# A change to a kernel

A Trainium2 kernel in raw Bass. Each change is traced through the code before it is run; then its result is given, and at the end why.

## The inputs

From the reference program:

~~~python
kernel_name = 'mk_prb_d2_jaxref_r8_0aa1d8'
~~~

The reference program's inputs, by name, type and shape:

~~~text
L0_attn_hidden_states: float32 [4, 1024, 256]
L0_attn_attention_mask: int32 [2, 512]
L0_attn_ln_g: float32 [256]
L0_attn_ln_b: float32 [256]
L0_attn_Wq: float32 [256, 256]
L0_attn_bq: float32 [256]
L0_attn_Wqa: float32 [256, 256]
L0_attn_bqa: float32 [256]
L0_attn_Wk: float32 [256, 256]
L0_attn_bk: float32 [256]
L0_attn_Wka: float32 [256, 256]
L0_attn_bka: float32 [256]
L0_attn_Wv: float32 [256, 256]
L0_attn_bv: float32 [256]
L0_ffn_lut: float32 [16]
L0_ffn_gate_idx: int32 [688, 256]
L0_ffn_up_idx: int32 [688, 256]
L0_ffn_down_idx: int32 [256, 688]
L1_attn_w_qkv: float32 [768, 256]
L1_attn_b_qkv: float32 [768]
L1_attn_w_o: float32 [256, 256]
L1_attn_b_o: float32 [256]
L1_ffn_gate_weight: float32 [8, 256]
L1_ffn_gate_w: float32 [8, 176, 256]
L1_ffn_up_w: float32 [8, 176, 256]
L1_ffn_down_w: float32 [8, 256, 176]
L1_ffn_sh_gate_w: float32 [352, 256]
L1_ffn_sh_up_w: float32 [352, 256]
L1_ffn_sh_down_w: float32 [256, 352]
~~~

## The kernel

This version passes the check below. Parts that the changes do not touch are left out, as marked.

~~~python
from contextlib import ExitStack
import concourse.bass as bass
from concourse import mybir
F32 = mybir.dt.float32
F32R = mybir.dt.float32r
BF16 = mybir.dt.bfloat16
I32 = mybir.dt.int32
ALU = mybir.AluOpType
ACT = mybir.ActivationFunctionType
AX = mybir.AxisListType
P = 128
B, S, D = 4, 1024, 256
# ... lines 13 to 16 left out
NT = B * S // P
# ... lines 18 to 27 left out
H, HD = 16, D // 16
# ... lines 29 to 33 left out
PART = 3
VW = 32
LANE = 32
def wait(eng, sem, value):
    if not isinstance(value, int) or value > 0:
        eng.wait_ge(sem, value)
# ... lines 40 to 65 left out
def build(nc, a, out, stop_after=None):
    with ExitStack() as whole:
        def persistent(name, shape, dt, ctx=whole):
            return ctx.enter_context(nc.sbuf_tensor(name, shape, dt))
        def sem(name):
            return whole.enter_context(nc.semaphore(name))
# ... lines 72 to 78 left out
        pair = persistent("stat_work", [P, 4, NT], F32)
# ... lines 80 to 91 left out
        if stop_after in (0, 1):
            block = whole.enter_context(nc.Block())
            @block.sync
            def _(sp):
                sp.dma_start(out.rearrange("b (n p) d -> p (b n) d", p=P), x_sb[:]).then_inc(stored, 16)
                sp.wait_ge(stored, 16)
def prepare_and_run_layer0(nc, a, scope, sem, x_sb, ident, mean, var, rstd, shift, stat_raw, eps_col, x_loaded):
    def sb(name, shape, dt, ctx=scope):
        return ctx.enter_context(nc.sbuf_tensor(name, shape, dt))
# ... lines 101 to 113 left out
    with ExitStack() as ctx:
# ... lines 115 to 140 left out
        def _(sp):
# ... lines 142 to 150 left out
        def _(act):
# ... lines 152 to 170 left out
        def _(pool):
# ... lines 172 to 177 left out
        def _(dve):
# ... lines 179 to 226 left out
        def _(pe):
            pe.wait_ge(w_loaded, 5 * 16)
            pe.wait_ge(small_loaded, 8 * 16)
            for i in (WQ, WK, WV):
                for c in range(KD):
                    for k in range(KD):
                        ins = pe.matmul(pb_bias[:, i * KD + c:i * KD + c + 1], w_raw[:, i, k, c * P:(c + 1) * P],
# ... lines 234 to 249 left out
def run_layer0(nc, scope, sem, x_sb, ident, rstd, shift, rstd_h, shift_h, ones, bias, w_hi, w_lo, f_hi, f_lo,
               gate_up, down):
    def sb(name, shape, dt=F32):
        return scope.enter_context(nc.sbuf_tensor(name, shape, dt))
# ... lines 254 to 260 left out
    ps = scope.enter_context(nc.psum_tensor("ps0", [P, 8, 512], F32))
# ... lines 262 to 280 left out
    def _(pe):
        def transposes(m, first=False):
            for t in range(2 * KD):
# ... lines 284 to 287 left out
                for j in range(TT):
                    ins = pe.transpose(ring[:, t, j * P:(j + 1) * P], tok[:, j, k * P:(k + 1) * P], ident[:])
                ins.then_inc(xt_ps, 1)
        def projection(i, first, hi, lo):
            for c in range(KD):
                for k in range(KD):
                    o = slice(c * P, (c + 1) * P)
                    ins = split3(pe, proj[:, c, :], w_hi[:, i, k, o], w_lo[:, i, k, o], hi[:, first + k, :],
                                 lo[:, first + k, :], k == 0, k == KD - 1)
                ins.then_inc(proj_ps, 1)
        def gate_and_up(n, c):
# ... lines 299 to 302 left out
            for w in range(2):
                for k in range(KD):
                    ins = split3(pe, ring[0:F0C[c], r + w, :], gate_up(f_hi, w, k, c), gate_up(f_lo, w, k, c),
                                 xt_hi[:, k, :], xt_lo[:, k, :], k == 0, k == KD - 1)
                ins.then_inc(gu_ps, 1)
        def down_chunk(n, c):
# ... lines 309 to 312 left out
            for j in range(TT):
# ... lines 314 to 319 left out
                ins = pe.matmul(acc[:, j, :], hid_hi[f, c % 2, t], down(f_lo, c), start=False, stop=False,
# ... lines 321 to 323 left out
        def body(n, u, last):
            wait(pe, xt_hi_ok, n * 4 + 4)
            wait(pe, xt_lo_ok, n * 4 + 4)
            wait(pe, attn_ok, n * KD)
            projection(WQ, KD, xt_hi, xt_lo)
            gate_and_up(n, 0)
            gate_and_up(n, 1)
            wait(pe, chi_ok, n * 2 * KD + KD)
            wait(pe, clo_ok, n * 2 * KD + KD)
            projection(WQA, 0, c_hi, c_lo)
            gate_and_up(n, 2)
            wait(pe, exp_ok, n * 2 * KD + KD)
            projection(WK, KD, xt_hi, xt_lo)
            down_chunk(n, 0)
            gate_and_up(n, 3)
            down_chunk(n, 1)
            gate_and_up(n, 4)
            down_chunk(n, 2)
            wait(pe, chi_ok, n * 2 * KD + 2 * KD)
            wait(pe, clo_ok, n * 2 * KD + 2 * KD)
            projection(WKA, 0, c_hi, c_lo)
            gate_and_up(n, 5)
            down_chunk(n, 3)
            wait(pe, exp_ok, n * 2 * KD + 2 * KD)
            projection(WV, KD, xt_hi, xt_lo)
            if not last:
                transposes(n + 1)
            down_chunk(n, 4)
            down_chunk(n, 5)
            wait(pe, attn_ok, n * KD + KD)
            for j in range(TT):
                for k in range(KD):
                    ins = pe.matmul(acc[:, j, k * P:(k + 1) * P], mixed[:, k, j * P:(j + 1) * P], ident[:],
                                    start=False, stop=(k == KD - 1 and j % 2 == 1), skip_group_check=True)
                if j % 2:
                    ins.then_inc(acc_ps, 1)
        steps(pe, body)
    @block.scalar
    def _(act):
# ... lines 363 to 368 left out
        def transposed(m):
            for t in range(2 * KD):
                wait(act, xt_ps, m * 4 + t + 1)
                act.activation(xt_hi[:, t, :], ring[:, t, :], ACT.Copy).then_inc(xt_hi_ok, 1)
# ... lines 373 to 378 left out
        def hidden_high(n, c):
# ... lines 380 to 383 left out
            act.activation(hid_hi[f, c % 2, :], hid[f, c % 2, :], ACT.Copy).then_inc(hid_hi_ok, 1)
        def exponentials(n, which, i):
            for c in range(KD):
                wait(act, proj_ps, n * 5 * KD + (3 * KD if which else KD) + c + 1)
                act.activation(e_sb[:, c, :], proj[:, c, :], ACT.Exp, scale=SCALE0,
                               bias=bias[:, i, c:c + 1]).then_inc(exp_ok, 1)
        twice_normalised(0)
        transposed(0)
        def body(n, u, last):
            for c in range(KD):
                wait(act, proj_ps, n * 5 * KD + c + 1)
                act.activation(q_sb[:, c, :], proj[:, c, :], ACT.Identity, bias=bias[:, WQ, c:c + 1]).then_inc(q_ok, 1)
            if not last:
                twice_normalised(n + 1)
            silu_of(n, 0)
            silu_of(n, 1)
            hidden_high(n, 0)
            hidden_high(n, 1)
            exponentials(n, 0, WQA)
            silu_of(n, 2)
            hidden_high(n, 2)
            silu_of(n, 3)
            silu_of(n, 4)
            hidden_high(n, 3)
            for c in range(KD):
                wait(act, mixed_ok, n * KD + c + 1)
                act.activation(c_hi[:, c, :], mixed[:, c, :], ACT.Copy).then_inc(chi_ok, 1)
            hidden_high(n, 4)
            exponentials(n, 1, WKA)
            silu_of(n, 5)
            hidden_high(n, 5)
            if not last:
                transposed(n + 1)
        steps(act, body)
    @block.gpsimd
    def _(pool):
        def hidden_low(n, c):
            wait(pool, hid_hi_ok, n * C0 + c + 1)
            f = slice(0, F0C[c])
            pool.tensor_tensor(hid_lo[f, c % 2, :], hid[f, c % 2, :], hid_hi[f, c % 2, :],
                               ALU.subtract).then_inc(hid_lo_ok, 1)
        def body(n, u, last):
            hidden_low(n, 0)
            hidden_low(n, 1)
            for c in range(KD):
                wait(pool, exp_ok, n * 2 * KD + c + 1)
                pool.tensor_tensor(q_sb[:, c, :], q_sb[:, c, :], e_sb[:, c, :], ALU.mult).then_inc(times_ok, 1)
            hidden_low(n, 2)
            hidden_low(n, 3)
            hidden_low(n, 4)
            for c in range(KD):
                wait(pool, exp_ok, n * 2 * KD + KD + c + 1)
                pool.tensor_tensor(q_sb[:, c, :], mixed[:, c, :], e_sb[:, c, :], ALU.mult).then_inc(times_ok, 1)
            hidden_low(n, 5)
        steps(pool, body)
    @block.vector
    def _(dve):
# ... lines 441 to 446 left out
        def transposed_low(m):
            for t in range(2 * KD):
                wait(dve, xt_hi_ok, m * 4 + t + 1)
                dve.tensor_tensor(xt_lo[:, t, :], ring[:, t, :], xt_hi[:, t, :], ALU.subtract).then_inc(xt_lo_ok, 1)
# ... lines 451 to 477 left out
        def body(n, u, last):
# ... lines 479 to 481 left out
            for c in range(KD):
                wait(dve, chi_ok, n * 2 * KD + c + 1)
                dve.tensor_tensor(c_lo[:, c, :], q_sb[:, c, :], c_hi[:, c, :], ALU.subtract).then_inc(clo_ok, 1)
# ... lines 485 to 500 left out
            for c in range(KD):
                wait(dve, chi_ok, n * 2 * KD + KD + c + 1)
                dve.tensor_tensor(c_lo[:, c, :], mixed[:, c, :], c_hi[:, c, :], ALU.subtract).then_inc(clo_ok, 1)
# ... lines 504 to 541 left out
def load_layer1(nc, a, ctx, sem, x_sb, mean, var, rstd, shift, stat_raw, eps_col, gu_hi, gu_lo, dn_hi, dn_lo, qkv_hi,
# ... lines 543 to 550 left out
        sem(n) for n in names.split())
# ... lines 552 to 557 left out
    def _(sp):
        sp.dma_start(qkv[:], a["w_qkv"].rearrange("(k p) o -> p k o", p=P)).then_inc(qkv_loaded, 16)
        sp.dma_start(rt[:], a["router"].rearrange("(k p) o -> p k o", p=P)).then_inc(qkv_loaded, 16)
        for w, (routed_w, shared_w) in enumerate((("gate_w", "sh_gate"), ("up_w", "sh_up"))):
            for k in range(KD):
# ... lines 563 to 565 left out
                sp.dma_start(gu[:, w, k, shared], a[shared_w][rows, :]).then_inc(gu_loaded, 16)
    @block.scalar
    def _(act):
# ... lines 569 to 579 left out
        act.activation(qkv_hi[:], qkv[:], ACT.Copy).then_inc(hi_ok, 1)
        act.activation(rt_hi[:], rt[:], ACT.Copy).then_inc(hi_ok, 1)
        wait(act, gu_loaded, 8 * 16)
        for w in range(2):
            for k in range(KD):
                act.activation(gu_hi[:, w, k, :], gu[:, w, k, :], ACT.Copy).then_inc(hi_ok, 1)
        wait(act, dn_loaded, (1 + C1 - CX) * 16)
        for h in range(2):
            c = slice(h * C1 // 2, (h + 1) * C1 // 2)
            act.activation(dn_hi[:, c, :], dn[:, c, :], ACT.Copy).then_inc(hi_ok, 1)
# ... lines 590 to 593 left out
    def _(pool):
# ... lines 595 to 612 left out
        pool.tensor_tensor(gu_lo[:, 1, 1, :], gu[:, 1, 1, :], gu_hi[:, 1, 1, :], ALU.subtract).then_inc(lo_pool, 1)
        wait(pool, hi_ok, 8)
        c = slice(C1 // 2, C1)
        pool.tensor_tensor(dn_lo[:, c, :], dn[:, c, :], dn_hi[:, c, :], ALU.subtract).then_inc(lo_pool, 1)
        wait(pool, lo_pool, 2)
    @block.vector
    def _(dve):
        stats_of(dve)
        wait(dve, hi_ok, 1)
        dve.tensor_tensor(qkv_lo[:], qkv[:], qkv_hi[:], ALU.subtract).then_inc(lo_dve, 1)
        wait(dve, hi_ok, 2)
        dve.tensor_tensor(rt_lo[:], rt[:], rt_hi[:], ALU.subtract).then_inc(lo_dve, 1)
        for i, (w, k) in enumerate(((0, 0), (0, 1), (1, 0))):
            wait(dve, hi_ok, 3 + i)
            dve.tensor_tensor(gu_lo[:, w, k, :], gu[:, w, k, :], gu_hi[:, w, k, :], ALU.subtract).then_inc(lo_dve, 1)
        wait(dve, hi_ok, 7)
        c = slice(0, C1 // 2)
        dve.tensor_tensor(dn_lo[:, c, :], dn[:, c, :], dn_hi[:, c, :], ALU.subtract).then_inc(lo_dve, 1)
# ... lines 631 to 637 left out
def layer1_steps(nc, scope, sem, x_sb, ident, rstd, shift, scratch, gu_hi, gu_lo, dn_hi, dn_lo, qkv_hi, qkv_lo,
                 rt_hi, rt_lo, expert_of, before8, before4, w_parts, bv_row, bo_row, qk_bias):
    def sb(name, shape, dt=F32):
        return scope.enter_context(nc.sbuf_tensor(name, shape, dt, side="right"))
# ... lines 642 to 655 left out
    ps = scope.enter_context(nc.psum_tensor("ps1", [P, 8, 512], F32))
# ... lines 657 to 663 left out
    (xtok, xt_ps, xt_hi_ok, xt_lo_ok, logits_ok, route, exp_ok, w_ready, turned_ps, w_turned_ok, qk_ps, part1, rest_ok, part2,
     part3, v_ps, v_ok, gu_ps, silu_ok, prod_ok, spread_ps, weighted_ok, hid_hi_ok, hid_lo_ok, down_ok,
     x2_ok, out_ok, ones_ok, ident_bf_ok) = (sem(n) for n in names)
# ... lines 667 to 671 left out
    def steps(eng, body):
# ... lines 673 to 676 left out
        body(NB - 1, (NB - 1) % 2, True)
# ... lines 678 to 684 left out
    def _(pe):
        def transposes(m, k):
# ... lines 687 to 692 left out
            for j in range(TT):
                ins = pe.transpose(misc[:, j * P:(j + 1) * P], x_tok[:, j, k * P:(k + 1) * P], ident[:])
            ins.then_inc(xt_ps, 1)
        def router(m, par):
            wait(pe, xt_hi_ok, m * KD + KD)
            wait(pe, xt_lo_ok, m * KD + KD)
            for j in range(TT):
                t = slice(j * P, (j + 1) * P)
                for k in range(KD):
# ... lines 702 to 705 left out
                    ins = pe.matmul(logits[:, j, :], xt_hi[:, par, k, t], rt_lo[:, k, :], start=False,
                                    stop=(k == KD - 1), skip_group_check=True)
            ins.then_inc(logits_ok, 1)
        def gate_and_up(n, par, i):
# ... lines 710 to 713 left out
            elif i == 1:
# ... lines 715 to 718 left out
            for w in range(2):
                for k in range(KD):
                    ins = split3(pe, ring[0:F1C[c], r + w, :], gu_hi[:, w, k, f], gu_lo[:, w, k, f],
                                 xt_hi[:, par, k, :], xt_lo[:, par, k, :], k == 0, k == KD - 1)
                ins.then_inc(gu_ps, 1)
# ... lines 724 to 728 left out
        def down_chunk(n, i):
# ... lines 730 to 735 left out
            for j in range(TT):
# ... lines 737 to 741 left out
                ins = pe.matmul(acc[:, j, :], hid_hi[f, i % 2, t], dn_lo[f, c, :], start=False, stop=(i == C1 - 1),
                                skip_group_check=True)
            ins.then_inc(down_ok, 1)
# ... lines 745 to 748 left out
        def body(n, par, last):
            wait(pe, silu_ok, n * C1)
            wait(pe, prod_ok, n * C1)
            for c in range(NQK):
                o = slice(c * P, (c + 1) * P)
                for k in range(KD):
                    ins = split3(pe, ring[:, c, :], qkv_hi[:, k, o], qkv_lo[:, k, o], xt_hi[:, par, k, :],
                                 xt_lo[:, par, k, :], k == 0, k == KD - 1)
                ins.then_inc(qk_ps, 1)
            for h in range(2):
                wait(pe, rest_ok, n * NQK + h + 1)
                o = slice(2 * D, 3 * D)
                for jj in range(2):
                    j = 2 * h + jj
                    t, dst = slice(j * P, (j + 1) * P), ring[:, h, jj * D:(jj + 1) * D]
                    for k in range(KD):
                        pe.matmul(dst, xt_hi[:, par, k, t], qkv_hi[:, k, o], start=(jj == 0 and k == 0), stop=False,
                                  skip_group_check=True)
                        pe.matmul(dst, xt_lo[:, par, k, t], qkv_hi[:, k, o], start=False, stop=False,
                                  skip_group_check=True)
                        ins = pe.matmul(dst, xt_hi[:, par, k, t], qkv_lo[:, k, o], start=False, stop=(k == KD - 1),
                                        skip_group_check=True)
                ins.then_inc(v_ps, 1)
            for i in range(C1):
                gate_and_up(n, par, i)
                if i == C1 - CX:
                    wait(pe, w_ready, n + 1)
                    for j in range(TT):
                        ins = pe.transpose(turned[:, j * P:(j + 1) * P], w_parts[:, j, :], ident_bf[:])
                    ins.then_inc(turned_ps, 1)
                if i >= 2:
                    down_chunk(n, i - 2)
                if ORDER1[i] < CX:
                    spread_weights(n, ORDER1[i])
                if i in TURN_AT and not last:
                    transposes(n + 1, TURN_AT.index(i))
            down_chunk(n, C1 - 2)
            if not last:
                router(n + 1, 1 - par)
            down_chunk(n, C1 - 1)
        steps(pe, body)
    @block.scalar
    def _(act):
        def transposed(m, par, k):
            wait(act, xt_ps, m * KD + k + 1)
            act.activation(xt_hi[:, par, k, :], misc, ACT.Copy).then_inc(xt_hi_ok, 1)
# ... lines 795 to 798 left out
        def second_part(n, c):
            wait(act, rest_ok, n * NQK + c + 1)
            act.activation(parts[:, c, 1, :], rest[:, c, :], ACT.Copy).then_inc(part2, 1)
# ... lines 802 to 811 left out
        def hidden_high(n, i):
# ... lines 813 to 818 left out
            act.activation(hid_hi[f, i % 2, :], hid[f, i % 2, :], ACT.Copy).then_inc(hid_hi_ok, 1)
        for k in range(KD):
            transposed(0, 0, k)
        def body(n, par, last):
            first_part(n, 0)
            first_part(n, 1)
            for c in range(2, NQK):
                second_part(n, c - 2)
                first_part(n, c)
            second_part(n, NQK - 2)
            second_part(n, NQK - 1)
            wait(act, route, n + 1)
            act.activation(score[:], logit[:], ACT.Exp).then_inc(exp_ok, 1)
            silu_of(n, 0)
            for i in range(1, C1):
                silu_of(n, i)
                hidden_high(n, i - 1)
                if i - 1 in TURN_AT and not last:
                    transposed(n + 1, 1 - par, TURN_AT.index(i - 1))
            hidden_high(n, C1 - 1)
        steps(act, body)
    @block.gpsimd
    def _(pool):
        pool.memset(v_sb[:], 0.0).then_inc(ones_ok, 1)
        wait(pool, ones_ok, 1)
        pool.memset(v_sb[:, :, :, HD:HD + 1], 1.0).then_inc(ones_ok, 1)
        wait(pool, ones_ok, 2)
        def hidden_low(n, i):
            wait(pool, hid_hi_ok, n * C1 + i + 1)
            f = slice(0, F1C[ORDER1[i]])
            pool.tensor_tensor(hid_lo[f, i % 2, :], hid[f, i % 2, :], hid_hi[f, i % 2, :],
                               ALU.subtract).then_inc(hid_lo_ok, 1)
        def body(n, par, last):
            for c in range(NQK):
                wait(pool, part2, n * NQK + c + 1)
                pool.tensor_tensor(parts[:, c, 2, :], rest[:, c, :], parts[:, c, 1, :],
                                   ALU.subtract).then_inc(part3, 1)
            for i in range(C1):
                hidden_low(n, i)
            for h in range(TT // 2):
                wait(pool, x2_ok, n * 2 + h + 1)
                t = bass.ds(n * TT + 2 * h, 2)
                pool.tensor_tensor(x_sb[:, t, :], x_sb[:, t, :],
                                   bo_row[:].rearrange("p (o d) -> p o d", o=1).broadcast_to([P, 2, D]),
                                   ALU.add).then_inc(out_ok, 1)
        steps(pool, body)
        wait(pool, out_ok, 2 * NB)
    @block.sync
    def _(sp):
        def store(b, u, base):
            for c in range(NQK):
                wait(sp, part3, base * NQK + c + 1)
# ... lines 871 to 873 left out
                sp.dma_start(dst.rearrange("b r p t -> p (b r) t"), parts[:, c, :, :]).then_inc(parts_out[c], 16)
            wait(sp, v_ok, base * 2 + 2)
            sp.dma_start(scratch["v"][bass.ds(base * TT, TT), :, :].rearrange("n p f -> p n f"),
                         v_sb[:].rearrange("p n h w -> p n (h w)")).then_inc(v_out, 16)
        with sp.Fori(0, B) as b:
            for u in range(S // BLK):
                store(b, u, b * (S // BLK) + u)
        wait(sp, v_out, NB * 16)
        for p in parts_out:
            wait(sp, p, NB * 16)
    @block.vector
    def _(dve):
        wait(dve, ones_ok, 2)
# ... lines 887 to 893 left out
        def transposed_low(m, par, k):
            wait(dve, xt_hi_ok, m * KD + k + 1)
            dve.tensor_tensor(xt_lo[:, par, k, :], misc, xt_hi[:, par, k, :], ALU.subtract).then_inc(xt_lo_ok, 1)
# ... lines 897 to 906 left out
        def ranks(chain, out_rank, values, before, n, g):
# ... lines 908 to 915 left out
            chain(dve.tensor_reduce(out_rank[:], ab, AX.X, ALU.add))
# ... lines 917 to 919 left out
        def chain_of(n):
            def chain(ins, needed=True):
                ins.then_inc(chained, 1)
# ... lines 923 to 928 left out
        def route_groups(n):
            chain = chain_of(n)
            wait(dve, exp_ok, n + 1)
            chain(dve.tensor_reduce(total[:], score[:], AX.X, ALU.add))
# ... lines 933 to 945 left out
        def route_weights(n):
# ... lines 947 to 949 left out
            for r in range(PART):
                part = w_parts[:, :, r * LANE:r * LANE + NX]
                if r < PART - 1:
                    chain(dve.tensor_copy(part, w_rest[:]))
                    chain(dve.tensor_tensor(w_rest[:], w_rest[:], part, ALU.subtract))
# ... lines 955 to 960 left out
        def body(n, par, last):
            done[0] = 1
            wait(dve, logits_ok, n + 1)
            dve.tensor_reduce(top[:], logits, AX.X, ALU.max).then_inc(chained, 1)
            wait(dve, chained, n * ROUTE_STEPS + 1)
            dve.tensor_tensor(logit[:], logits, top[:].rearrange("p (t a) -> p t a", a=1).broadcast_to([P, TT, NX]),
                              ALU.subtract).then_inc(route, 1)
            for c in range(NQK):
                wait(dve, part1, n * NQK + c + 1)
                wait(dve, part3, (n - 1) * NQK + c + 1)
                dve.scalar_tensor_tensor(rest[:, c, :], ring[:, c, :], qk_bias[:, c:c + 1], parts[:, c, 0, :],
                                         ALU.add, ALU.subtract).then_inc(rest_ok, 1)
            for h in range(2):
# ... lines 974 to 977 left out
                dve.tensor_tensor(v_sb[:, 2 * h:2 * h + 2, :, 0:HD], src,
                                  bv_row[:].rearrange("p (o h d) -> p o h d", o=1, h=H).broadcast_to([P, 2, H, HD]),
                                  ALU.add).then_inc(v_ok, 1)
            route_groups(n)
            for i in range(C1):
# ... lines 983 to 993 left out
                if i == TURN_AT[0] - 2 and not last:
                    normalised(n + 1)
                if i in TURN_AT and not last:
                    transposed_low(n + 1, 1 - par, TURN_AT.index(i))
            for h in range(TT // 2):
                wait(dve, down_ok, n * C1 + C1)
                t = bass.ds(n * TT + 2 * h, 2)
                dve.tensor_tensor(x_sb[:, t, :], x_sb[:, t, :], acc[:, 2 * h:2 * h + 2, :], ALU.add).then_inc(x2_ok, 1)
        steps(dve, body)
        wait(dve, x2_ok, 2 * NB)
HG = 4
NHG = H // HG
# ... lines 1006 to 1019 stand in the diff
PER_BATCH = sum(len(t) for t in TASKS.values())
def task_number(b, hg, task, arg):
    before = sum(len(TASKS[g]) for g in range(hg)) + [t[1:] for t in TASKS[hg]].index((task, arg))
    return b * PER_BATCH + before + 1 - CARRIED - (1 if isinstance(b, int) and b == B else 0)
def run_layer1_attention(nc, a, scope, sem, x_sb, ident, scratch, out):
    def sb(name, shape, dt=F32):
# ... lines 1026 to 1038 stand in the diff
    ps = scope.enter_context(nc.psum_tensor("ps2", [P, 8, 512], F32))
    scores = ps[:, 0:4, :].rearrange("p (u j) n -> p u j n", u=2)
# ... lines 1041 to 1049 stand in the diff
    def batches(eng, body):
        body(0, False)
        with eng.Fori(1, B - 1) as b:
            body(b, False)
        body(B - 1, True)
    def tasks_at(b, hg, s):
        for i, (at, task, arg) in enumerate(TASKS[hg]):
            carried = isinstance(b, int) and b == 0 and hg == 0 and i < CARRIED
            ended = isinstance(b, int) and b == B - 1 and hg == NHG - 1 and task == "maxima"
# ... lines 1059 to 1068 stand in the diff
    def _(sp):
        sp.dma_start(wo[:], a["w_o"].rearrange("(k p) o -> p k o", p=P)).then_inc(wo_in, 16)
        def load_qk(b, hg):
            for i, parts in enumerate(SLOTS):
                for name, stack, part in zip(("q_parts", "k_parts"), (q_stack, k_stack), parts):
                    src = scratch[name][bass.ds(b, 1), part, hg * HG * HD:(hg + 1) * HG * HD, :]
                    sp.dma_start(stack[i * HD:(i + 1) * HD, hg, :, :],
                                 src.rearrange("b (h d) t -> d (b h) t", h=HG)).then_inc(qk_in[hg], 16)
        def load_v(b, hg):
            src = scratch["v"][bass.ds(b * KT, KT), :, hg * HG * VW:(hg + 1) * HG * VW]
            sp.dma_start(v_cur[:, hg, :, :], src.rearrange("n p f -> p n f")).then_inc(v_in[hg], 16)
        def turn_maxima(number, hg):
            sp.wait_ge(spare_done, number + 1)
            for r in range(PART):
                n = UNITS // 2
                sp.dma_start(q_stack[ROWS + r:ROWS + r + 1, hg, :, :].rearrange("o j (q t) -> o (j q) t", t=P),
                             m_rows[r * n:(r + 1) * n, :]).then_inc(m_in, 16)
        load_qk(0, 0)
        load_v(0, 0)
        load_qk(0, 1)
        turn_maxima(0, 0)
        def store(b, hg, half, o):
            sp.wait_ge(spare_done, task_number(b, hg, "project", (half, o)) + 1)
            t = bass.ds(b * KT + (2 * o if half == 0 else 2 * o - 4), 2)
            sp.dma_start(out.rearrange("b (n p) d -> p (b n) d", p=P)[:, t, :], x_sb[:, t, :]).then_inc(out_done, 16)
        def body(b, last):
# ... lines 1095 to 1101 stand in the diff
                    load_v(b + (hg + 1) // NHG, (hg + 1) % NHG)
                for s in range(STEPS):
                    for task, arg in tasks_at(b, hg, s):
                        if task == "project":
                            store(b, hg, *arg)
                        if task == "maxima":
                            turn_maxima(task_number(b, hg, task, arg), (hg + 1) % NHG)
        batches(sp, body)
        for o in range(2):
            store(B, 0, 1, o)
        sp.wait_ge(out_done, 4 * B * 16)
    @block.gpsimd
# ... lines 1114 to 1130 stand in the diff
            j, qt, kh = unit(u)
            wait(pe, reduced, g * UNITS + u - 1)
# ... lines 1133 to 1148 stand in the diff
            if task == "turn":
                done = (b * NHG + hg) * 2 + (1 if arg == 0 else 0)
                pe.wait_ge(o_out, done)
                for t in range(4):
                    ins = pe.transpose(spare[:, t * P:(t + 1) * P], o_sb[:, t * P:(t + 1) * P], ident[:])
            elif task == "maxima":
                pe.wait_ge(split_ok, b * NHG + hg + 2)
                ins = pe.transpose(spare[0:PART * UNITS // 2, 0:P // 2].bitcast(BF16),
                                   m_parts[:].rearrange("p r n -> p (r n)"), ident_b[:])
            elif task == "features":
                half, k = arg
                for t in range(4):
                    ins = pe.transpose(spare[:, t * P:(t + 1) * P], att[:, 4 * half + t, k * P:(k + 1) * P], ident[:])
            else:
                half, o = arg
                for tt in range(2):
                    t, dst = slice((2 * o + tt) * P, (2 * o + tt + 1) * P), spare[:, tt * D:(tt + 1) * D]
                    for k in range(KD):
                        pe.matmul(dst, at_hi[:, k, t], wo_hi[:, k, :], start=(tt == 0 and k == 0), stop=False,
                                  skip_group_check=True)
                        pe.matmul(dst, at_lo[:, k, t], wo_hi[:, k, :], start=False, stop=False, skip_group_check=True)
                        ins = pe.matmul(dst, at_hi[:, k, t], wo_lo[:, k, :], start=False, stop=(k == KD - 1),
                                        skip_group_check=True)
            ins.then_inc(spare_ps, 1)
        pe.wait_ge(ones_ok, 1)
        pe.wait_ge(ident_ok, 1)
        pe.wait_ge(wo_lo_ok, 1)
        pe.wait_ge(qk_in[0], 2 * len(SLOTS) * 16)
        for u in range(UNITS):
            max_block(0, 0, u)
        pe.wait_ge(split_ok, 1)
# ... lines 1180 to 1202 stand in the diff
        for task, arg in TAIL:
            spare_task(task_number(B, 0, task, arg), B, 0, task, arg)
    @block.scalar
    def _(act):
# ... lines 1207 to 1219 stand in the diff
            else:
                before = (b, hg - 1) if hg else (b - 1, NHG - 1)
                act.wait_ge(spare_ps, task_number(*before, "turn", 0) + 1)
            act.activation(o_sb[:], o_ps[:], ACT.Copy).then_inc(o_out, 1)
# ... lines 1224 to 1241 stand in the diff
            if task == "features":
                high(task_number(B, 0, task, arg), arg)
    @block.vector
    def _(dve):
# ... lines 1246 to 1269 stand in the diff
                h = (b * NHG + hg) * 2 + (0 if arg == 0 else -1)
                src = spare[:, :].rearrange("p (t j w) -> p t j w", t=4, j=HG)
                dve.reciprocal(inv[:], src[:, :, :, HD]).then_inc(inv_ok, 1)
                dve.wait_ge(inv_ok, h + 1)
                g = hg if arg == 0 else (hg - 1) % NHG
                half = arg
                dst = att[:, 4 * half:4 * half + 4, g * HG * HD:(g + 1) * HG * HD]
# ... lines 1277 to 1285 stand in the diff
                dve.tensor_tensor(at_lo[:, k, :], spare[:, :], at_hi[:, k, :], ALU.subtract).then_inc(spare_done, 1)
            else:
                half, o = arg
# ... lines 1289 to 1310 stand in the diff
_T = {"L0_attn_Wq": "Wq", "L0_attn_Wk": "Wk", "L0_attn_Wv": "Wv", "L0_attn_Wqa": "Wqa", "L0_attn_Wka": "Wka",
      "L0_ffn_gate_idx": "gate_idx", "L0_ffn_up_idx": "up_idx", "L0_ffn_down_idx": "down_idx",
      "L1_attn_w_qkv": "w_qkv", "L1_attn_w_o": "w_o", "L1_ffn_gate_weight": "router", "L1_ffn_gate_w": "gate_w",
      "L1_ffn_up_w": "up_w", "L1_ffn_down_w": "down_w", "L1_ffn_sh_gate_w": "sh_gate", "L1_ffn_sh_up_w": "sh_up",
      "L1_ffn_sh_down_w": "sh_down"}
_COLUMNS = {"L0_attn_bq": "bq", "L0_attn_bk": "bk", "L0_attn_bv": "bv", "L0_attn_bqa": "bqa", "L0_attn_bka": "bka",
            "L0_attn_ln_g": "ln_g", "L0_attn_ln_b": "ln_b", "L1_attn_b_qkv": "b_qkv"}
_ROWS = {"L0_ffn_lut": "lut", "L1_attn_b_qkv": "b_qkv_row", "L1_attn_b_o": "b_o"}
def lay_out(inputs):
    import numpy as _np
    laid = {"x": _np.ascontiguousarray(inputs["L0_attn_hidden_states"]).reshape(B * S, D)}
    for name, short in _T.items():
        laid[short] = _np.ascontiguousarray(_np.swapaxes(_np.asarray(inputs[name]), -1, -2))
# ... lines 1324 to 1339 left out
~~~

## The check

Each version is built for the chip and then run in the instruction-level simulator with its race detector on. The run must end, and the outputs must be finite and agree with the reference within bounds. A version can fail by a data race, a semaphore race, a deadlock, NaN or inf, wrong values, a read of memory that it has not written, or a refusal by the build. The simulator fills memory that was never written with NaN and refuses most reads of bytes that still belong to an earlier tile.

## Change 1, to the kernel above

~~~diff
--- before.py
+++ after.py
@@ -1006,14 +1006,15 @@
 NG = B * NHG
 KT = S // P
 HALF = S // 2
-STEPS = 2 * KT * 2
+STEPS = 2 * KT
 UNITS = HG * KT * 2
-LEAD = 8
+PER_STEP = UNITS // STEPS
+LEAD = 3
 ROWS = 6 * HD
 SLOTS = ((0, 0), (1, 0), (2, 0), (0, 1), (1, 1), (0, 2))
-TASKS = {hg: [(2, "turn", 1), (18, "turn", 0), (26, "maxima", 0)] for hg in range(NHG)}
-TASKS[0] += [(5, "features", (1, 0)), (7, "features", (1, 1)), (10, "project", (1, 0)), (12, "project", (1, 1))]
-TASKS[NHG - 1] += [(20, "features", (0, 0)), (21, "features", (0, 1)), (22, "project", (0, 0)), (24, "project", (0, 1))]
+TASKS = {hg: [(1, "turn", 1), (9, "turn", 0), (13, "maxima", 0)] for hg in range(NHG)}
+TASKS[0] += [(2, "features", (1, 0)), (3, "features", (1, 1)), (5, "project", (1, 0)), (6, "project", (1, 1))]
+TASKS[NHG - 1] += [(10, "features", (0, 0)), (11, "features", (0, 1)), (12, "project", (0, 0)), (14, "project", (0, 1))]
 for tasks in TASKS.values():
     tasks.sort()
 CARRIED = 5
@@ -1026,13 +1027,13 @@
         return scope.enter_context(nc.sbuf_tensor(name, shape, dt))
     q_stack, k_stack = (sb(n, [P, NHG, HG, S], BF16) for n in ("q_stack", "k_stack"))
     v_cur = sb("v_cur", [P, NHG, KT, HG * VW])
-    probs = sb("probs", [P, 2, 2, HALF])
+    probs = sb("probs", [P, 2, HG, HALF])
     o_sb = sb("o_sb", [P, HALF])
     att = sb("att", [P, KT, D])
     at_hi, at_lo = sb("at_hi", [P, KD, HALF], F32R), sb("at_lo", [P, KD, HALF], F32R)
     wo, wo_hi, wo_lo = sb("wo", [P, KD, D]), sb("wo_hi", [P, KD, D], F32R), sb("wo_lo", [P, KD, D], F32R)
     inv = sb("inv", [P, 4, HG])
-    half_max, neg_max, m_rest = sb("half_max", [P, UNITS]), sb("neg_max", [P, UNITS // 2]), sb("m_rest", [P, UNITS // 2])
+    half_max, neg_max, m_rest = sb("half_max", [P, 2, UNITS]), sb("neg_max", [P, UNITS // 2]), sb("m_rest", [P, 2, UNITS // 2])
     m_parts = sb("m_parts", [P, PART, UNITS // 2], BF16)
     m_rows = sb("m_rows", [PART * UNITS // 2, P], BF16)
     ident_b = sb("ident_b", [P, P], BF16)
@@ -1041,9 +1042,9 @@
     maxima, o_ps, spare = ps[:, 4:6, :], ps[:, 6, :], ps[:, 7, :]
     qk_in = [sem(f"at_qk_in{i}") for i in range(NHG)]
     v_in = [sem(f"at_v_in{i}") for i in range(NHG)]
-    names = ("at_wo_in at_wo_hi at_wo_lo at_ones at_ident at_scores_ps at_exp at_pv at_max_ps at_reduced at_o_out "
+    names = ("at_wo_in at_wo_hi at_wo_lo at_ones at_ident at_scores_ps at_exp at_pv at_max_ps at_reduced at_min at_o_out "
              "at_spare_ps at_spare_done at_split at_m_in at_inv at_high at_out").split()
-    (wo_in, wo_hi_ok, wo_lo_ok, ones_ok, ident_ok, scores_ps, exp_ok, pv_ok, max_ps, reduced, o_out, spare_ps,
+    (wo_in, wo_hi_ok, wo_lo_ok, ones_ok, ident_ok, scores_ps, exp_ok, pv_ok, max_ps, reduced, min_ok, o_out, spare_ps,
      spare_done, split_ok, m_in, inv_ok, high_ok, out_done) = (sem(n) for n in names)
     TAIL = [(task, arg) for _, task, arg in TASKS[0][:CARRIED]]
     block = scope.enter_context(nc.Block())
@@ -1059,10 +1060,10 @@
             if at == s and not carried and not ended:
                 yield task, arg
     def max_units(b, hg, s, last):
-        ahead, u = (1, s + LEAD) if s < STEPS - LEAD else (2, s + LEAD - STEPS)
+        ahead, at = (1, s + LEAD) if s < STEPS - LEAD else (2, s + LEAD - STEPS)
         if last and hg + ahead >= NHG:
             return []
-        return [(b * NHG + hg + ahead, (hg + ahead) % NHG, 2 * u + i) for i in range(2)]
+        return [(b * NHG + hg + ahead, (hg + ahead) % NHG, PER_STEP * at + i) for i in range(PER_STEP)]
     def unit(u):
         return u // (2 * KT), u // 2 % KT, u % 2
     @block.sync
@@ -1095,7 +1096,7 @@
             for hg in range(NHG):
                 g = b * NHG + hg
                 if not (last and hg >= NHG - 2):
-                    wait(sp, scores_ps, (g - 1) * STEPS)
+                    wait(sp, scores_ps, (g - 1) * STEPS * 2)
                     load_qk(b + (hg + 2) // NHG, (hg + 2) % NHG)
                 if not (last and hg == NHG - 1):
                     wait(sp, pv_ok, (g - 2) * STEPS)
@@ -1114,17 +1115,36 @@
     def _(pool):
         pool.memset(k_stack[ROWS:P, :, :, :], 1.0).then_inc(ones_ok, 1)
         pool.wait_ge(ones_ok, 1)
+        in_split = sem("at_in_split")
+        def split_maxima(g):
+            pool.wait_ge(min_ok, g + 1)
+            pool.tensor_copy(m_parts[:, 0, :], neg_max[:]).then_inc(in_split, 1)
+            pool.wait_ge(in_split, g * 4 + 1)
+            pool.tensor_tensor(m_rest[:, 0, :], neg_max[:], m_parts[:, 0, :], ALU.subtract).then_inc(in_split, 1)
+            pool.wait_ge(in_split, g * 4 + 2)
+            pool.tensor_copy(m_parts[:, 1, :], m_rest[:, 0, :]).then_inc(in_split, 1)
+            pool.wait_ge(in_split, g * 4 + 3)
+            pool.tensor_tensor(m_rest[:, 1, :], m_rest[:, 0, :], m_parts[:, 1, :], ALU.subtract).then_inc(in_split, 1)
+            pool.wait_ge(in_split, g * 4 + 4)
+            pool.tensor_copy(m_parts[:, 2, :], m_rest[:, 1, :]).then_inc(split_ok, 1)
+        def body(b, last):
+            for hg in range(NHG):
+                if not (last and hg == NHG - 1):
+                    pool.wait_ge(scores_ps, (b * NHG + hg) * STEPS * 2 + 1)
+                    split_maxima(b * NHG + hg + 1)
+        split_maxima(0)
+        batches(pool, body)
     @block.tensor
     def _(pe):
-        def score_block(b, hg, t, s):
-            if s == 0:
+        def score_block(b, hg, t, s, pair):
+            if s == 0 and pair == 0:
                 pe.wait_ge(qk_in[hg], (b + 1) * 2 * len(SLOTS) * 16)
                 pe.wait_ge(m_in, (b * NHG + hg + 1) * PART * 16)
-            wait(pe, exp_ok, t - 1)
-            half, kt, pair = s // (2 * KT), s // 2 % KT, s % 2
+            wait(pe, exp_ok, 2 * t + pair - 1)
+            half, kt = s // KT, s % KT
             for jj in range(2):
                 j = 2 * pair + jj
-                ins = pe.matmul(scores[:, s % 2, jj, :], k_stack[0:ROWS + PART, hg, j, kt * P:(kt + 1) * P],
+                ins = pe.matmul(scores[:, pair, jj, :], k_stack[0:ROWS + PART, hg, j, kt * P:(kt + 1) * P],
                                 q_stack[0:ROWS + PART, hg, j, half * HALF:(half + 1) * HALF], start=True, stop=True)
             ins.then_inc(scores_ps, 1)
         def max_block(g, hg, u):
@@ -1133,16 +1153,15 @@
             pe.matmul(maxima[:, u % 2, :], q_stack[0:ROWS, hg, j, qt * P:(qt + 1) * P],
                       k_stack[0:ROWS, hg, j, kh * HALF:(kh + 1) * HALF], start=True, stop=True).then_inc(max_ps, 1)
         def weighted_values(b, hg, t, s):
-            half, kt, pair = s // (2 * KT), s // 2 % KT, s % 2
+            half, kt = s // KT, s % KT
             if s == 0:
                 pe.wait_ge(v_in[hg], (b + 1) * 16)
-            if kt == 0 and pair == 0:
+            if kt == 0:
                 wait(pe, o_out, (b * NHG + hg) * 2 + half)
-            pe.wait_ge(exp_ok, t + 1)
-            for jj in range(2):
-                j = 2 * pair + jj
+            pe.wait_ge(exp_ok, 2 * t + 2)
+            for j in range(HG):
                 ins = pe.matmul(o_ps[32 * j:32 * j + VW, :], v_cur[:, hg, kt, j * VW:(j + 1) * VW],
-                                probs[:, s % 2, jj, :], start=(kt == 0), stop=(kt == KT - 1))
+                                probs[:, s % 2, j, :], start=(kt == 0), stop=(kt == KT - 1))
             ins.then_inc(pv_ok, 1)
         def spare_task(n, b, hg, task, arg):
             wait(pe, spare_done, n)
@@ -1180,23 +1199,33 @@
         pe.transpose(spare[0:PART * UNITS // 2, 0:P // 2].bitcast(BF16), m_parts[:].rearrange("p r n -> p (r n)"),
                      ident_b[:]).then_inc(spare_ps, 1)
         pe.wait_ge(qk_in[1], 2 * len(SLOTS) * 16)
-        for u in range(2 * LEAD):
+        for u in range(PER_STEP * LEAD):
             max_block(1, 1, u)
-        score_block(0, 0, 0, 0)
+        for pair in range(2):
+            score_block(0, 0, 0, 0, pair)
         def body(b, last):
             for hg in range(NHG):
                 g = b * NHG + hg
                 for s in range(STEPS):
                     t = g * STEPS + s
-                    if s < STEPS - 1:
-                        score_block(b, hg, t + 1, s + 1)
-                    elif not (last and hg == NHG - 1):
-                        score_block(b + (hg + 1) // NHG, (hg + 1) % NHG, t + 1, 0)
-                    for mg, mh, u in max_units(b, hg, s, last):
-                        if u == 0:
-                            pe.wait_ge(qk_in[mh], (b + (hg + 2) // NHG + 1) * 2 * len(SLOTS) * 16)
-                        max_block(mg, mh, u)
+                    units = max_units(b, hg, s, last)
+                    def next_scores(pair):
+                        if s < STEPS - 1:
+                            score_block(b, hg, t + 1, s + 1, pair)
+                        elif not (last and hg == NHG - 1):
+                            score_block(b + (hg + 1) // NHG, (hg + 1) % NHG, t + 1, 0, pair)
+                    def next_maxima(i):
+                        if units:
+                            max_block(*units[i])
+                    if units and units[0][2] == 0:
+                        pe.wait_ge(qk_in[units[0][1]], (b + (hg + 2) // NHG + 1) * 2 * len(SLOTS) * 16)
+                    next_scores(0)
+                    next_maxima(0)
+                    next_scores(1)
+                    next_maxima(1)
+                    next_maxima(2)
                     weighted_values(b, hg, t, s)
+                    next_maxima(3)
                     for task, arg in tasks_at(b, hg, s):
                         spare_task(task_number(b, hg, task, arg), b, hg, task, arg)
         batches(pe, body)
@@ -1207,13 +1236,14 @@
         act.wait_ge(wo_in, 16)
         act.activation(wo_hi[:], wo[:], ACT.Copy).then_inc(wo_hi_ok, 1)
         def exponentials(t, s):
-            act.wait_ge(scores_ps, t + 1)
-            wait(act, pv_ok, t - 1)
-            act.activation(probs[:, s % 2, :, :], scores[:, s % 2, :, :], ACT.Exp,
-                           scale=1.0 / HD ** 0.5).then_inc(exp_ok, 1)
+            for pair in range(2):
+                act.wait_ge(scores_ps, 2 * t + pair + 1)
+                wait(act, pv_ok, t - 1)
+                act.activation(probs[:, s % 2, 2 * pair:2 * pair + 2, :], scores[:, pair, :, :], ACT.Exp,
+                               scale=1.0 / HD ** 0.5).then_inc(exp_ok, 1)
         def take_out(b, hg, half):
             h = (b * NHG + hg) * 2 + (0 if half == 0 else -1)
-            act.wait_ge(pv_ok, (h + 1) * (STEPS // 2))
+            act.wait_ge(pv_ok, (h + 1) * KT)
             if half == 0:
                 if not (isinstance(b, int) and b == 0 and hg == 0):
                     act.wait_ge(spare_ps, task_number(b, hg, "turn", 1) + 1)
@@ -1224,18 +1254,25 @@
         def high(n, arg):
             act.wait_ge(spare_ps, n + 1)
             act.activation(at_hi[:, arg[1], :], spare[:, :], ACT.Copy).then_inc(high_ok, 1)
+        def maxima_out(g, n):
+            act.wait_ge(spare_ps, n + 1)
+            wait(act, m_in, g * PART * 16)
+            act.activation(m_rows[:], spare[0:PART * UNITS // 2, 0:P // 2].bitcast(BF16), ACT.Copy).then_inc(spare_done, 1)
+        maxima_out(0, 0)
         def body(b, last):
             for hg in range(NHG):
                 g = b * NHG + hg
                 for s in range(STEPS):
                     exponentials(g * STEPS + s, s)
-                    if s == STEPS // 2:
+                    if s == KT:
                         take_out(b, hg, 0)
                     if s == 0 and not (isinstance(b, int) and b == 0 and hg == 0):
                         take_out(b, hg, 1)
-                    for task, arg in tasks_at(b, hg, s):
+                    for task, arg in tasks_at(b, hg, s - 1):
                         if task == "features":
                             high(task_number(b, hg, task, arg), arg)
+                        if task == "maxima":
+                            maxima_out(g + 1, task_number(b, hg, task, arg))
         batches(act, body)
         take_out(B, 0, 1)
         for task, arg in TAIL:
@@ -1246,24 +1283,9 @@
         dve.tensor_copy(ident_b[:], ident[:]).then_inc(ident_ok, 1)
         dve.wait_ge(wo_hi_ok, 1)
         dve.tensor_tensor(wo_lo[:], wo[:], wo_hi[:], ALU.subtract).then_inc(wo_lo_ok, 1)
-        in_split = sem("at_in_split")
-        def reduce_block(g, u):
+        def reduce_block(g, hg, u):
             dve.wait_ge(max_ps, g * UNITS + u + 1)
-            dve.tensor_reduce(half_max[:, u:u + 1], maxima[:, u % 2, :], AX.X, ALU.max, negate=True).then_inc(reduced, 1)
-        def split_maxima(g):
-            halves = half_max[:].rearrange("p (n k) -> p n k", k=2)
-            dve.wait_ge(reduced, g * UNITS + UNITS)
-            dve.tensor_tensor(neg_max[:], halves[:, :, 0], halves[:, :, 1], ALU.min).then_inc(in_split, 1)
-            dve.wait_ge(in_split, g * 5 + 1)
-            dve.tensor_copy(m_parts[:, 0, :], neg_max[:]).then_inc(in_split, 1)
-            dve.wait_ge(in_split, g * 5 + 2)
-            dve.tensor_tensor(m_rest[:], neg_max[:], m_parts[:, 0, :], ALU.subtract).then_inc(in_split, 1)
-            dve.wait_ge(in_split, g * 5 + 3)
-            dve.tensor_copy(m_parts[:, 1, :], m_rest[:]).then_inc(in_split, 1)
-            dve.wait_ge(in_split, g * 5 + 4)
-            dve.tensor_tensor(neg_max[:], m_rest[:], m_parts[:, 1, :], ALU.subtract).then_inc(in_split, 1)
-            dve.wait_ge(in_split, g * 5 + 5)
-            dve.tensor_copy(m_parts[:, 2, :], neg_max[:]).then_inc(split_ok, 1)
+            dve.tensor_reduce(half_max[:, hg % 2, u:u + 1], maxima[:, u % 2, :], AX.X, ALU.max, negate=True).then_inc(reduced, 1)
         def spare_task(n, b, hg, task, arg):
             dve.wait_ge(spare_ps, n + 1)
             if task == "turn":
@@ -1277,9 +1299,6 @@
                 dve.tensor_tensor(dst.rearrange("p t (j d) -> p t j d", j=HG), src[:, :, :, 0:HD],
                                   inv[:].rearrange("p t (j o) -> p t j o", o=1).broadcast_to([P, 4, HG, HD]),
                                   ALU.mult).then_inc(spare_done, 1)
-            elif task == "maxima":
-                dve.wait_ge(m_in, (b * NHG + hg + 1) * PART * 16)
-                dve.tensor_copy(m_rows[:], spare[0:PART * UNITS // 2, 0:P // 2].bitcast(BF16)).then_inc(spare_done, 1)
             elif task == "features":
                 half, k = arg
                 dve.wait_ge(high_ok, 4 * b + 2 * half + k + 1 - (4 if half else 0))
@@ -1289,22 +1308,26 @@
                 tile = bass.ds(b * KT + 4 * half - (KT if half else 0) + 2 * o, 2)
                 dve.tensor_tensor(x_sb[:, tile, :], x_sb[:, tile, :],
                                   spare[:, :].rearrange("p (t d) -> p t d", t=2), ALU.add).then_inc(spare_done, 1)
+        def whole_maxima(g, hg):
+            halves = half_max[:, hg % 2, :].rearrange("p (n k) -> p n k", k=2)
+            wait(dve, split_ok, g)
+            dve.wait_ge(reduced, g * UNITS + UNITS)
+            dve.tensor_tensor(neg_max[:], halves[:, :, 0], halves[:, :, 1], ALU.min).then_inc(min_ok, 1)
         for u in range(UNITS):
-            reduce_block(0, u)
-        split_maxima(0)
-        dve.wait_ge(spare_ps, 1)
-        dve.tensor_copy(m_rows[:], spare[0:PART * UNITS // 2, 0:P // 2].bitcast(BF16)).then_inc(spare_done, 1)
-        for u in range(2 * LEAD):
-            reduce_block(1, u)
+            reduce_block(0, 0, u)
+        whole_maxima(0, 0)
+        for u in range(PER_STEP * LEAD):
+            reduce_block(1, 1, u)
         def body(b, last):
             for hg in range(NHG):
                 for s in range(STEPS):
                     if s == STEPS - LEAD and not (last and hg == NHG - 1):
-                        split_maxima(b * NHG + hg + 1)
-                    for g, _, u in max_units(b, hg, s, last):
-                        reduce_block(g, u)
+                        whole_maxima(b * NHG + hg + 1, (hg + 1) % NHG)
+                    for unit_of in max_units(b, hg, s, last):
+                        reduce_block(*unit_of)
                     for task, arg in tasks_at(b, hg, s):
-                        spare_task(task_number(b, hg, task, arg), b, hg, task, arg)
+                        if task != "maxima":
+                            spare_task(task_number(b, hg, task, arg), b, hg, task, arg)
         batches(dve, body)
         for task, arg in TAIL:
             spare_task(task_number(B, 0, task, arg), B, 0, task, arg)
~~~

### Trace

1. Hunks in order.
 - Constants: STEPS 32 to 16, PER_STEP = 64/16 = 4, LEAD 3, task steps halved.
 - Buffers: `probs` [P,2,4,512] (+8 KiB per partition), `half_max` [P,2,64], `m_rest` [P,2,32]; new semaphore `min_ok`.
 - `max_units`: 4 units per step.
 - SP: `scores_ps` threshold times 2.
 - Pool: takes over `split_maxima`, waiting on `min_ok` and, in its body, `scores_ps`.
 - PE: `score_block` per pair, `weighted_values` over 4 heads, a new interleave.
 - ACT: two exponentials per step, `take_out` threshold, `maxima_out` writing `m_rows`.
 - DVE: split and maxima copy removed, `whole_maxima` added.

2. Units. UNITS = 4*8*2 = 64. With LEAD 3, the prologue does 12 units of group 1. Step s = 0 of group 0 gives at = 3, units 12..15; s = 12 gives at = 15, units 60..63; s = 13 gives ahead 2, at = 0, units 0..3; s = 15 gives units 8..11. The next group at s = 0 continues at 12. Each group gets 64 units in order, and `g * UNITS + u` stays monotone.

3. Score PSUM. `scores[:, pair, jj, :]` covers banks 0-1 for pair 0 and 2-3 for pair 1. Block index is 2t+pair, and its predecessor in the same banks is 2t+pair-2, whose exponential makes `exp_ok` 2t+pair-1. The wait is `exp_ok >= 2t + pair - 1`, which is exact. ACT waits for `scores_ps >= 2t+pair+1`. Closed.

4. `probs` slot s%2: ACT at step t overwrites data of t-2, read by `weighted_values(t-2)`, which completes `pv_ok` = t-1. The wait is `pv_ok, t - 1`. The slot parity carries across groups since STEPS is even. `weighted_values` waits for `exp_ok >= 2t+2`, both pairs. Each head's output starts at partition 32j in bank 6, its own quadrant, so the four `start` flags do not clear each other. Closed.

5. Does PE deadlock between scores and values? PE at step t issues scores t+1 pair 0, needing `exp_ok >= 2t+1`, that is exponential (t, 0). ACT produces it after `pv_ok >= t-1`, made by PE at step t-2. Pair 1 needs `exp_ok >= 2t+2`. No cycle here.

6. `take_out`. Half 0 at s == KT = 8: h = 2g, wait `pv_ok >= (2g+1)*8` = 16g+8, values of steps 0..7. ACT reaches this after exponentials of step 8, which need `pv_ok >= 16g+7`. PE at step 7 issues scores of step 8, then values 7. PE at step 8 first issues scores 9 (needing `exp_ok` for step 8, issued before `take_out`), then values 8 with kt = 0 waits `o_out >= 2g+1`. Half 1 at s == 0 of the next group: h = 2g-1, wait 16g. Before it ACT waits `spare_ps` of the earlier turn.
 - For half 0, `take_out` waits the "turn 1" of this group, at step 1, issued by PE at step 1. For half 1 at s = 0 it waits turn 0 of the previous group, at step 9. Turn 1 needs `o_out >= (2g)`; turn 0 needs 2g+1, produced at ACT step 8, and PE is at step 9. PE's step 9 first needs scores 10, so `exp_ok` for step 9, then the turn. Order holds.

7. `maxima_out`. The task sits at step 13 in PE, and ACT handles tasks of s - 1, so at s = 14. "features" at 2, 3, 10, 11 are handled at ACT steps 3, 4, 11, 12. At s = 0, s - 1 = -1 matches nothing; no task is at 15, so none is lost.
 - Can PE wait for ACT in a loop? After PE's features at step 2, the next spare task is features (1,1) at step 3, waiting `spare_done` for the first, which needs DVE, which needs `high_ok` from ACT at its step 3 after exponentials(3). Those need scores 3 (PE step 2) and `pv_ok >= t-1`, step 1 values. PE is at the end of step 3, after scores 4 and values 3. Closed.
 - Maxima at 13, project (0,1) at 14 in the last head group: PE waits `spare_done` from `maxima_out` at ACT step 14, after exponentials(14), whose scores PE issued at step 13. Closed.

8. `spare_done` counting. One task, one increment: ACT for maxima, DVE for the others. Can increments from two engines meet a wait ambiguously? PE issues task n only after `spare_done >= n`, so at most one task is open. Consumers wait for `spare_ps >= n+1`. Ordered. Other waits on `spare_done` in SP, `task_number + 1`, take the same count.

9. TASKS[3] sorted: (1 turn 1), (9 turn 0), (10), (11), (12), (13 maxima), (14). TASKS[0]: turn 1 at 1, features at 2, 3, project 5, 6, turn 0, maxima. CARRIED = 5 still covers turn 1, two features and two projects. `task_number` offsets match. Before, project (0,1) at 24 and maxima at 26 had the reverse order; project is now after maxima, so at the last batch the ended maxima precedes a project. `task_number` of the last project counts maxima. In batch B-1 no maxima is issued for head group 3, yet index of project (0,1) is after it.

10. Real numbers. PER_BATCH: each TASKS has 3, plus 4 and 4, total 20. For b = 3, hg = 3: before = 7+3+3 = 13. Indices in the group: turn 1 0, turn 0 1, features 2, 3, project (0,0) 4, maxima 5, project (0,1) 6. `task_number(3,3,"project",(0,1))` = 60+13+6+1-5 = 75. The preceding issued task, project (0,0), has number 73. The skipped maxima would have been 74. PE's `spare_task` waits `spare_done >= 75`, but after task 73 finishes only 74 increments exist. In the old code maxima was last (index 6), and `task_number(B, ...)` subtracts 1 for exactly the skipped maxima.

11. Is `spare_done` possibly incremented elsewhere to reach 75? Count: the prologue gives 1 (task 0). Batch 0 issues 20-5 = 15, numbers 1..15: first is hg 0 turn 0, index 5, number 0+5+1-5 = 1. Batches 1, 2 issue 20 each, reaching number 55; batch 3 starts at 56 and through project (0,0) ends at 60+17+1-5 = 73. Increments after it: 74. `ended` is true for `b == B - 1 and hg == NHG - 1 and task == "maxima"`, with b the Python integer 3 from `body(B - 1, True)`. So PE waits for 75, which only the project or tail tasks could supply, and those follow on PE itself.

12. Could the PE wait line differ? It is `wait(pe, spare_done, n)` with n = 75, an integer, so `eng.wait_ge`. DVE's project waits `spare_ps >= 76`, also unreachable. SP's store waits `spare_done >= 76`. All wait for ever.

13. Earlier faults? Pool split: `whole_maxima(g)` waits `split_ok >= g` before overwriting `neg_max`, and `min_ok` and `half_max` parity are ordered by it. `m_parts` slot 0 is rewritten after `scores_ps >= 32(g-1)+1`, whose score waited `m_in`, implying the earlier transpose was done. Does Pool's rewrite of `m_rest` conflict? Same-core partitions, and the chain waits run 4g+1..4g+4; the last copy is ordered by `split_ok`, PE and `scores_ps`. SBUF only, legal for Pool. ACT `m_rows` waits `m_in >= 48g`, its earlier readers. `maxima[:, u % 2]` waits `reduced` as before. SP's `scores_ps >= 32(g-1)` covers the q_stack reads of group g-2; max reads of the slot precede those scores. DVE's `whole_maxima` at s == 13 follows 60..63 reduced at s = 12.
 - PE at step 13 maxima waits `split_ok >= g+2`, from DVE before its step-13 tasks. No cycle.

14. Weighing. The riskier-looking moves, Pool's split and ACT's `m_rows`, are closed by `split_ok`, `scores_ps` and `m_in`. The reordering of maxima before project (0,1) leaves a hole in the numbering in the last batch's last head group, and PE waits for a `spare_done` of 75 when 74 is the most that can arrive. That is certain on every schedule. The forecast is that the run stalls there.

Verdict before the run: it deadlocks (chance of passing: 4 in 100).

### Result

The version deadlocked.

~~~text
DeadlockException: Deadlock detected!
simulate(): machine quiescent with 43 timeline(s) still parked — deadlock:
  core 0 I-14223: parked on SemWait { wait: SyncWait { sync_type: semaphore, id: 217, ant_name: Some("at_spare_done"), wait_mode: sem_ge_imm, wait_value: Some(75), wait_reg: None }, receive_overhead_ns: 29 }
  core 0 I-16181: parked on SemWait { wait: SyncWait { sync_type: semaphore, id: 211, ant_name: Some("at_pv"), wait_mode: sem_ge_imm, wait_value: Some(256), wait_reg:
~~~

## Trying a fix

Steps 9 to 12 found it. The message's `at_spare_done` wait for 75 is project (0,1), placed at 14 after maxima at 13, while only 74 increments exist. The printed `at_pv` line, cut after 256, is likely ACT's final `take_out`, which waits downstream.

~~~diff
--- before.py
+++ after.py
@@ -1015,5 +1015,5 @@
 TASKS = {hg: [(1, "turn", 1), (9, "turn", 0), (13, "maxima", 0)] for hg in range(NHG)}
 TASKS[0] += [(2, "features", (1, 0)), (3, "features", (1, 1)), (5, "project", (1, 0)), (6, "project", (1, 1))]
-TASKS[NHG - 1] += [(10, "features", (0, 0)), (11, "features", (0, 1)), (12, "project", (0, 0)), (14, "project", (0, 1))]
+TASKS[NHG - 1] += [(10, "features", (0, 0)), (11, "features", (0, 1)), (12, "project", (0, 0)), (12, "project", (0, 1))]
 for tasks in TASKS.values():
     tasks.sort()
~~~

Both projects now sort before maxima, so the last project is number 74, the skipped maxima is last, and the tail starts at 75 as `task_number(B, ...)` assumes. PE waits for DVE between the two projects of step 12, and DVE needs only work already issued. ACT still takes maxima at step 14. No space changes. The remaining risk is a fault in the tail that the stall hid. Chance of passing: 90 in 100.

The patched version passed the check.

The run confirms the renumbering, with project (0, 1) at 74 and the tail from 75, and the stall hid no second fault that this check finds; the patched version was not run on a chip. The patch cures the fault. It gives up the steps between the last two projects: PE reaches the second in step 12 right after the first and waits there for DVE. Subtracting the skipped maxima in `task_number` for that project would be another place.

## Why change 1 failed

The rule that decides the case is the code's own counting: PE may issue spare task n only after n increments of `spare_done`, so the tasks that are issued must carry consecutive numbers. `task_number` makes up for the skipped maxima only for b == B. Before the change maxima was the last entry of its group, at 26 after 24, so no other task of the last batch had a number beyond it. A chip would hang too: the Trainium skill's page on debugging hangs lists unsatisfiable semaphore waits as a cause.

The trace in hindsight. The forecast was right. Step 10 decided it, and step 11 confirmed the count batch by batch. Two side remarks are false, though neither carries the forecast. Step 1 says the task steps are halved, but in the last head group 22 became 12 and 24 became 14, where the halves are 11 and 12, and that 14 is what put project (0, 1) after maxima. Step 13 says that `split_ok` comes from DVE; in this version Pool's `split_maxima` increments it, after DVE's `min_ok`, and the conclusion that there is no cycle still holds. The closures in steps 3 to 8 and 13, on `scores`, `probs`, `take_out`, Pool's split and ACT's `m_rows`, fit the patched version, which keeps those lines and passed. The one exception is the last bullet of step 7: it closes maxima before project (0, 1) by `maxima_out`, which holds only in the batches that issue that maxima, and steps 10 to 12 show that the last batch does not. The trace named no second fault, and none appeared; its deciding steps rest on printed lines.

To carry over. When a schedule table is re-timed and semaphore targets come from positions in it, recount the targets in the batch where an entry is skipped: an entry sorted after the skipped one waits for an increment that never comes, unless its number is reduced too, it is placed before the skipped one, or the missing increment is supplied.
